# A change to a kernel

A Trainium2 kernel in Tile for eight cores. Each change is traced through the code before it is run; then its result is given, and at the end why.

## The inputs

From the reference program:

~~~python
kernel_name = 'mk_recurrent_d1_jaxref_r8_319757'
~~~

The reference program's inputs, by name, type and shape, before any split over the cores:

~~~text
L0_attn_x: bfloat16 [16, 256, 128]
L0_attn_W_re0: bfloat16 [128, 64]
L0_attn_b_re0: bfloat16 [64]
L0_attn_W_im0: bfloat16 [128, 64]
L0_attn_b_im0: bfloat16 [64]
L0_attn_W_re1: bfloat16 [128, 64]
L0_attn_b_re1: bfloat16 [64]
L0_attn_W_im1: bfloat16 [128, 64]
L0_attn_b_im1: bfloat16 [64]
L0_attn_W_gate: bfloat16 [128, 128]
L0_attn_b_gate: bfloat16 [128]
L0_ffn_Wg: bfloat16 [128, 8]
L0_ffn_bg: bfloat16 [8]
L0_ffn_W1: bfloat16 [8, 128, 512]
L0_ffn_W2: bfloat16 [8, 512, 128]
L0_ffn_W3: bfloat16 [8, 128, 512]
~~~

## The kernel

This version passes the check below.

~~~python
import ml_dtypes
import numpy as np
from concourse import bass, dve_ops, mybir
from concourse.libnrt import (
    PhysicalAddress,
    get_dma_mask_from_physical,
    logical_to_physical_core_id,
)
AF = mybir.ActivationFunctionType
OP = mybir.AluOpType
AX = mybir.AxisListType
BF = mybir.dt.bfloat16
F16 = mybir.dt.float16
F32 = mybir.dt.float32
I32 = mybir.dt.int32
U16 = mybir.dt.uint16
ET = mybir.EngineType
E, D, H = 8, 128, 512
CAP = 256
BIG = 3.38e38
RND16 = 1.5 * 2.0 ** 27
R_SC = (0.999, 0.9)
TH_SC = (0.01, 1.0)
PADC = 264
GRP = ((0, 2), (2, 4), (4, 6), (6, 8))
def input_shard_spec():
    return {"L0_attn_x": (("core_a", "core_b", "hbm"), None, None)}
def _scan_consts():
    p = np.arange(128)
    out = np.zeros((128, 4, 3, 128))
    for s in range(2):
        r, th = R_SC[s], TH_SC[s]
        for i, d in enumerate((-1, 0, 1)):
            k = 2 * (p[None, :] - p[:, None]) + d
            mag = np.where(k >= 0, 0.5 * (1 - r) * r ** np.maximum(k, 0), 0.0)
            out[:, 2 * s, i] = mag * np.cos(th * k)
            out[:, 2 * s + 1, i] = -mag * np.sin(th * k)
    return out.reshape(128, -1).astype(ml_dtypes.bfloat16)
def kernel(tc, ins, outs):
    nc = tc.nc
    out = outs[0]
    P = "L0_attn_"
    x = ins[P + "x"]
    tt_d = nc.inline_tensor(_scan_consts(), name="k_scan")
    pe, act, dve, pool, sp = nc.tensor, nc.scalar, nc.vector, nc.gpsimd, nc.sync
    with (
        tc.sbuf_pool(name="sb", bufs=1) as sb,
        tc.sbuf_pool(name="wk", bufs=5) as wk,
        tc.psum_pool(name="psa", bufs=2) as psA,
        tc.psum_pool(name="psb", bufs=3) as psB,
        tc.psum_pool(name="psy", bufs=1) as psY,
        tc.psum_pool(name="psx", bufs=1) as psX,
    ):
        x_sb = sb.tile([128, 4, 128], BF, name="x_sb")
        recv = [sb.tile([128, 8, 256], BF, name=f"recv{h}") for h in range(2)]
        ctx = tc.manual_schedule(engines={ET.PE, ET.Activation, ET.DVE, ET.Pool})
        ctx.__enter__()
        zero = sb.tile([128, 512], BF, name="zero")
        dve.memset(zero[:], 0.0)
        dif_i = sb.tile([128, 128], I32, name="dif_i")
        pool.iota(dif_i[:], [[1, 128]], base=0, channel_multiplier=-1)
        tie = sb.tile([128, 4, E], I32, name="tie")
        pool.iota(tie[:], [[0, 4], [-1, E]], base=7, channel_multiplier=0)
        e2_i = sb.tile([128, 4, E], I32, name="e2_i")
        pool.iota(e2_i[:], [[0, 4], [2, E]], base=0, channel_multiplier=0)
        eb_i = sb.tile([128, 16], I32, name="eb_i")
        pool.iota(eb_i[:], [[0, 2], [256, E]], base=0, channel_multiplier=0)
        val_i = sb.tile([128, 8], I32, name="val_i")
        pool.iota(val_i[:], [[256, 2], [0, 2], [128, 2]], base=0, channel_multiplier=1)
        it_i = sb.tile([128, 128], I32, name="it_i")
        pool.iota(it_i[:], [[0, 8], [1, 16]], base=0, channel_multiplier=0)
        col_i = sb.tile([128, 128], I32, name="col_i")
        pool.iota(col_i[:], [[16, 128]], base=0, channel_multiplier=0)
        blk_i = sb.tile([128, 8], I32, name="blk_i")
        pool.iota(blk_i[:], [[-16, 8]], base=0, channel_multiplier=1)
        eye = sb.tile([128, 128], BF, name="eye")
        dve.tensor_scalar(eye[:], dif_i[:], 0.0, None, OP.is_equal)
        cen = sb.tile([128, 128], BF, name="cen")
        dve.tensor_scalar(cen[:], dif_i[:], 0.0, 1.0 / 128, OP.is_equal, OP.subtract)
        low = sb.tile([128, 128], BF, name="low")
        dve.tensor_scalar(low[:], dif_i[:], 0.0, None, OP.is_gt)
        one = sb.tile([128, 128], BF, name="one")
        dve.memset(one[:], 1.0)
        eb = sb.tile([128, 4 * E], BF, name="eb")
        dve.tensor_copy(eb[:], e2_i[:].rearrange("p a b -> p (a b)"))
        m75 = sb.tile([128, 4 * E], BF, name="m75")
        dve.memset(m75[:], -7.5 / 128)
        eb75 = sb.tile([128, 16], F32, name="eb75")
        dve.tensor_scalar(eb75[:], eb_i[:], 7.5, None, OP.subtract)
        val = sb.tile([128, 8], F32, name="val")
        dve.tensor_copy(val[:], val_i[:])
        it16 = sb.tile([128, 128], F16, name="it16")
        dve.tensor_scalar(it16[:], it_i[:], 7.5, None, OP.subtract)
        col16 = sb.tile([128, 128], F16, name="col16")
        dve.tensor_copy(col16[:], col_i[:])
        blk_f = sb.tile([128, 8], I32, name="blk_f")
        dve.tensor_scalar(blk_f[:], blk_i[:], 4, None, OP.arith_shift_right)
        sel_i = sb.tile([128, 128], I32, name="sel_i")
        dve.tensor_scalar(sel_i[:], dif_i[:], 15, None, OP.bitwise_and)
        blk = sb.tile([128, 8], F32, name="blk")
        dve.tensor_scalar(blk[:], blk_f[:], 0.0, None, OP.is_equal)
        sel = sb.tile([128, 128], F16, name="sel")
        dve.tensor_scalar(sel[:], sel_i[:], 0.0, None, OP.is_equal)
        eye, cen, low, one = eye[:], cen[:], low[:], one[:]
        it16, col16 = it16[:], col16[:]
        with tc.collective(
            replica_groups=[list(range(8))], shared_outs=[r[:] for r in recv], sems=2
        ) as cc:
            sp.dma_start(
                out=x_sb[:].rearrange("p (b c) d -> p b (c d)", c=2),
                in_=x.rearrange("b (p c) d -> p b (c d)", c=2),
            )
            act.preload_act_table_set("sqrt_and_others")
            wg = sb.tile([128, E], BF, name="wg")
            act.dma_start(out=wg[:], in_=ins["L0_ffn_Wg"][:, :])
            bg = sb.tile([128, E], BF, name="bg")
            act.dma_start(out=bg[:], in_=ins["L0_ffn_bg"][:].partition_broadcast(128))
            wb = sb.tile([128, 4, 64], BF, name="wb")
            bb = sb.tile([128, 4, 64], BF, name="bb")
            pool.memset(bb[:], 0.0)
            names = ("re0", "im0", "re1", "im1")
            for i, nm in enumerate(names):
                pool.dma_start(out=wb[:, i, :], in_=ins[P + "W_" + nm][:, :])
            w1 = sb.tile([128, E, H], BF, name="w1")
            w3 = sb.tile([128, E, H], BF, name="w3")
            w2 = sb.tile([128, E, 4, D], BF, name="w2")
            W1, W3 = (ins["L0_ffn_" + k].rearrange("e d h -> d e h") for k in ("W1", "W3"))
            W2 = ins["L0_ffn_W2"].rearrange("e (p j) d -> p e j d", j=4)
            tt = sb.tile([128, 4, 384], BF, name="tt")
            wgate = sb.tile([128, 128], BF, name="wgate")
            bgate = sb.tile([128, 128], BF, name="bgate")
            pool.memset(bgate[:], 0.0)
            def load_w(lo, hi):
                sl = slice(lo, hi)
                sp.dma_start(out=w1[:, sl], in_=W1[:, sl])
                sp.dma_start(out=w3[:, sl], in_=W3[:, sl])
                sp.dma_start(out=w2[:, sl], in_=W2[:, sl])
            load_w(0, 1)
            load_w(1, 2)
            load_w(2, 4)
            for i, nm in enumerate(names):
                sp.dma_start(out=bb[0:1, i, :], in_=ins[P + "b_" + nm][:].unsqueeze(0))
            load_w(4, 6)
            load_w(6, 8)
            sp.dma_start(out=tt[:].rearrange("p a b -> p (a b)"), in_=tt_d[:, :])
            sp.dma_start(out=wgate[:], in_=ins[P + "W_gate"][:, :])
            sp.dma_start(out=bgate[0:1], in_=ins[P + "b_gate"][:].unsqueeze(0))
            rpe = [pe.shape_register(i) for i in range(16)]
            ract = [[act.shape_register(2 * (i % 8) + k) for k in range(2)] for i in range(16)]
            ryo = [[act.shape_register(16 + 2 * (i % 8) + k) for k in range(2)] for i in range(16)]
            rdve = [[dve.shape_register(2 * i + k) for k in range(2)] for i in range(16)]
            kpe = [pe.to_reg(1)]
            kact = [act.to_reg(v) for v in (1, 2, CAP, PADC, 0)]
            kdve = [dve.to_reg(v) for v in (1, 2, CAP, PADC)]
            why = "counts of at most 256 tokens and their prefix sums, by construction"
            def load(row, eng, mx, mn):
                return nc.values_load_multi_w_load_instructions(
                    row[0:1, :], engines=(eng,), min_val=mn, max_val=mx,
                    skip_runtime_bounds_check_because=why)[1]
            def shapes(eng, regs, k, cnt, lo_, hi_):
                for i in range(lo_, hi_, 2):
                    eng.move_shape(regs[i] + regs[i + 1],
                                   [[(k[0], cnt[j]), (s, k[1]), (k[0], k[0]), (k[0], k[0])]
                                    for j in (i, i + 1) for s in k[2:4]])
            def shapes_y(lo_, hi_):
                k = kact
                for i in range(lo_, hi_, 2):
                    act.move_shape(ryo[i] + ryo[i + 1],
                                   [[(k[0], nact[j]), (st_, k[1]), (k[0], k[0]), (k[0], k[0])]
                                    for j in (i, i + 1) for st_ in (k[4], oact[j])])
            eps = sb.tile([128, 1], F32, name="eps")
            dve.memset(eps[:], 1e-5)
            idx = [sb.tile([128, 4, 34], U16, name=f"idx{b}") for b in range(2)]
            idy = [sb.tile([128, 34], U16, name=f"idy{b}") for b in range(2)]
            yall = [sb.tile([128, 1024], BF, name=f"yall{b}") for b in range(2)]
            y_ps = [psY.tile([128, 512], F32, name=f"y_ps{k}") for k in range(2)]
            def warm(n_):
                for k in range(n_):
                    pe.matmul(y_ps[k % 2][:], zero[:, 0:128], zero[:])
            warm(4)
            rst = sb.tile([128, 2, E], F32, name="rst")
            pool.memset(rst[:], 1.0)
            pool.memset(rst[:, :, 0:1], 0.0)
            for b in range(2):
                pool.memset(idx[b][:, :, 32:34], 0)
                pool.memset(idy[b][:, 32:34], 0)
            pool.memset(yall[0][:], 0.0)
            ps_xt = psB.tile([128, 512], BF, name="ps_xt", tag="B")
            for c in range(4):
                pe.transpose(ps_xt[:, c * 128:(c + 1) * 128], x_sb[:, c, :], eye)
            ps_wg = psB.tile([128, E], F32, name="ps_wg", tag="B")
            pe.matmul(ps_wg[:], cen, wg[:])
            xt = sb.tile([128, 512], BF, name="xt")
            warm(2)
            for i in range(2):
                act.copy(xt[:, i * 256:(i + 1) * 256], ps_xt[:, i * 256:(i + 1) * 256])
            st = sb.tile([128, 4, 6], F32, name="st")
            mv = sb.tile([128, 4, 2], F32, name="mv")
            wghl = sb.tile([128, 2, E], BF, name="wghl")
            for c in range(3):
                dve.bn_stats(st[:, c, :], x_sb[:, c, :])
            dve.tensor_copy(wghl[:, 0, :], ps_wg[:])
            dve.bn_stats(st[:, 3, :], x_sb[:, 3, :])
            dve.tensor_tensor(wghl[:, 1, :], ps_wg[:], wghl[:, 0, :], OP.subtract)
            for c in range(4):
                dve.bn_aggr(mv[:, c, :], st[:, c, :])
            ps_l = psB.tile([128, 4, E], F32, name="ps_l", tag="B")
            for c in range(4):
                for k in range(2):
                    pe.matmul(ps_l[:, c, :], xt[:, c * 128:(c + 1) * 128], wghl[:, k, :],
                              start=(k == 0), stop=(k == 1))
            sd = sb.tile([128, 4, 1], F32, name="sd")
            act.activation(sd[:], mv[:, :, 1:2], AF.Sqrt, bias=eps[:])
            act.preload_act_table_set("silu_and_others")
            rstd = sb.tile([128, 4, 1], F32, name="rstd")
            dve.reciprocal(rstd[:], sd[:])
            nmr = sb.tile([128, 2], F32, name="nmr")
            xn = sb.tile([128, 4, 128], BF, name="xn")
            for c in range(2):
                pool.tensor_scalar(xn[:, c, :], x_sb[:, c, :], mv[:, c, 0:1], rstd[:, c, :],
                                   OP.subtract, OP.mult)
            l0 = sb.tile([128, 4, E], F32, name="l0")
            dve.tensor_tensor(l0[:], ps_l[:], rstd[:].to_broadcast([128, 4, E]), OP.mult)
            dve.scalar_tensor_tensor(nmr[:], mv[:, 2:4, 0], -1.0, rstd[:, 2:4, 0], OP.mult, OP.mult)
            for c in range(2, 4):
                act.activation(xn[:, c, :], x_sb[:, c, :], AF.Identity, bias=nmr[:, c - 2:c - 1],
                               scale=rstd[:, c, :])
            l1 = sb.tile([128, 4, E], F32, name="l1")
            dve.tensor_tensor(l1[:], l0[:], bg[:].unsqueeze(1).to_broadcast([128, 4, E]), OP.add)
            lg = sb.tile([128, 4, E], F32, name="lg")
            dve.scalar_tensor_tensor(lg[:].bitcast(I32), l1[:].bitcast(I32), -8, tie[:],
                                     OP.bitwise_and, OP.bitwise_or)
            m8 = sb.tile([128, 4, 8], F32, name="m8")
            for c in range(4):
                dve.max(m8[:, c, :], lg[:, c, :])
            mk = sb.tile([128, 4, E], BF, name="mk")
            dve.tensor_tensor(mk[:], lg[:], m8[:, :, 1:2].to_broadcast([128, 4, E]), OP.is_ge)
            ps_r = psB.tile([128, 4, E], F32, name="ps_r", tag="B")
            warm(5)
            pe.matmul(ps_r[:].rearrange("p c e -> p (c e)"), one, eb[:], start=True, stop=False)
            pe.matmul(ps_r[:].rearrange("p c e -> p (c e)"), one, m75[:], start=False, stop=False)
            pe.matmul(ps_r[:].rearrange("p c e -> p (c e)"), low,
                      mk[:].rearrange("p c e -> p (c e)"), start=False, stop=False)
            mk4 = mk[:].rearrange("p (b c) e -> p b c e", c=2)
            pe.matmul(ps_r[:].rearrange("p (b c) e -> p b c e", c=2)[:, :, 1, :], one,
                      mk4[:, :, 0, :], start=False, stop=True)
            ps_c = psB.tile([128, 2, E], F32, name="ps_c", tag="B")
            for c in range(2):
                pe.matmul(ps_c[:], one, mk4[:, :, c, :], start=(c == 0), stop=(c == 1))
            warm(1)
            dm = sb.tile([128, 4], F32, name="dm")
            dve.tensor_tensor(dm[:], m8[:, :, 0], m8[:, :, 1], OP.subtract)
            th = sb.tile([128, 4], F32, name="th")
            act.activation(th[:], dm[:], AF.Tanh, scale=0.5)
            oh = sb.tile([128, 2, 4, E], BF, name="oh")
            dve.tensor_tensor(
                oh[:], lg[:].unsqueeze(1).to_broadcast([128, 2, 4, E]),
                m8[:, :, 0:2].rearrange("p q k -> p k q").unsqueeze(3).to_broadcast([128, 2, 4, E]),
                OP.is_equal)
            pr = sb.tile([128, 2, 4, E], F32, name="pr")
            dve.tensor_tensor(pr[:], oh[:], ps_r[:].unsqueeze(1).to_broadcast([128, 2, 4, E]), OP.mult)
            nrow = sb.tile([1, 16], U16, name="nrow")
            dve.tensor_scalar(nrow[:], ps_c[0:1].rearrange("p b e -> p (b e)"), 1.0, None, OP.max)
            pos = sb.tile([128, 8], F32, name="pos")
            dve.tensor_reduce(pos[:], pr[:].rearrange("p k q e -> p (k q) e"), AX.X, OP.add)
            wt = sb.tile([128, 2, 4], F32, name="wt")
            dve.tensor_scalar(wt[:, 0, :], th[:], 0.5, 0.5, OP.mult, OP.add)
            hi = sb.tile([128, 8], F32, name="hi")
            dve.tensor_scalar(hi[:], pos[:], RND16, RND16, OP.add, OP.subtract)
            dve.tensor_scalar(wt[:, 1, :], th[:], -0.5, 0.5, OP.mult, OP.add)
            lo = sb.tile([128, 8], F32, name="lo")
            dve.tensor_tensor(lo[:], pos[:], hi[:], OP.subtract)
            av = sb.tile([128, 8, 128], F16, name="av")
            ob = sb.tile([128, 8, 128], F16, name="ob")
            obc = sb.tile([128, 2, 2, 32], F16, name="obc")
            xw = sb.tile([128, 2, 4, 128], BF, name="xw")
            xwt = [sb.tile([128, 512], BF, name=f"xwt{b}") for b in range(2)]
            xs = [[sb.tile([128, 516], BF, name=f"xs{b}{g}") for g in range(4)] for b in range(2)]
            def weigh(b, eng, c, k):
                q = 2 * b + c
                if eng is act:
                    act.activation(xw[:, k, q, :], xn[:, q, :], AF.Copy, scale=wt[:, k, q:q + 1])
                else:
                    eng.tensor_scalar(xw[:, k, q, :], xn[:, q, :], wt[:, k, q:q + 1], None, OP.mult)
            def weigh_t(b, pool_=psX, tag="X"):
                ps = pool_.tile([128, 2, 2, 128], BF, name="ps_xw", tag=tag)
                for c in range(2):
                    for k in range(2):
                        pe.transpose(ps[:, k, c, :], xw[:, k, 2 * b + c, :], eye)
                return ps
            KC = ((0, 0), (0, 1), (1, 0), (1, 1))
            def kq(b, k, c):
                return k * 4 + 2 * b + c
            def put(b, lo_, hi_, ps):
                dve.tensor_copy(idx[b][:, lo_:hi_, 0:32], ps[:].rearrange("p (g w) -> p g w", w=32))
            def index_a(b, sel_=KC):
                for k, c in sel_:
                    q = kq(b, k, c)
                    dve.tensor_scalar(av[:, q, :], it16, lo[:, q:q + 1], None, OP.is_equal)
            def index_b(b, lo_, hi_, sel_=KC):
                cs_ = slice(lo_ * 32, hi_ * 32)
                for k, c in sel_:
                    q = kq(b, k, c)
                    dve.tensor_scalar(ob[:, q, cs_], col16[:, cs_], hi[:, q:q + 1], val[:, q:q + 1],
                                      OP.is_equal, OP.mult)
            def index_m(b, lo_, hi_):
                ps = psX.tile([128, (hi_ - lo_) * 32], F32, name="ps_i", tag="X")
                cs_ = slice(lo_ * 32, hi_ * 32)
                for n_, (k, c) in enumerate(KC):
                    q = kq(b, k, c)
                    pe.matmul(ps[:], av[:, q, :], ob[:, q, cs_], start=(n_ == 0), stop=(n_ == 3))
                return ps
            def gather(b, lo_, hi_):
                for g in range(lo_, hi_):
                    pool.indirect_copy(xs[b][g][:], xwt[b][:], idx[b][:, g, 0:33], True)
            obq = obc[:].rearrange("p k c w -> p (k c) w")
            q0 = lambda t: t[:].rearrange("p (k b c) -> p k b c", k=2, b=2)[:, :, 0, :]
            dve.tensor_tensor(obc[:], col16[:, 0:32].unsqueeze(1).unsqueeze(1).to_broadcast([128, 2, 2, 32]),
                              q0(hi).unsqueeze(3).to_broadcast([128, 2, 2, 32]), OP.is_equal)
            weigh(0, pool, 0, 1)
            weigh(0, act, 0, 0)
            weigh(0, act, 1, 0)
            weigh(0, act, 1, 1)
            weigh(1, pool, 0, 0)
            weigh(1, pool, 0, 1)
            index_a(0)
            dve.tensor_tensor(obc[:], obc[:], q0(val).unsqueeze(3).to_broadcast([128, 2, 2, 32]), OP.mult)
            ndve = load(nrow, ET.DVE, CAP, 1)
            shapes(dve, rdve, kdve, ndve, 0, 4)
            ps_xn = psB.tile([128, 512], BF, name="ps_xn", tag="B")
            for c in range(4):
                pe.transpose(ps_xn[:, c * 128:(c + 1) * 128], xn[:, c, :], eye)
            xnt = sb.tile([128, 512], BF, name="xnt")
            warm(1)
            ps_xw0 = weigh_t(0, psA, "A")
            xv = lambda b, k: xwt[b][:].rearrange("p (k c) -> p k c", k=2)[:, k, :]
            act.copy(xv(0, 0), ps_xw0[:, 0].rearrange("p c w -> p (c w)"))
            ps_i0 = psB.tile([128, 32], F32, name="ps_i", tag="B")
            for n_, (k, c) in enumerate(KC):
                pe.matmul(ps_i0[:], av[:, kq(0, k, c), :], obq[:, n_, :], start=(n_ == 0), stop=(n_ == 3))
            put(0, 0, 1, ps_i0)
            dve.tensor_copy(xv(0, 1), ps_xw0[:, 1].rearrange("p c w -> p (c w)"))
            gather(0, 0, 1)
            weigh(1, act, 1, 0)
            weigh(1, act, 1, 1)
            npe = load(nrow, ET.PE, CAP, 1)
            for i in range(0, 16, 4):
                pe.move_shape(rpe[i:i + 4], [[(kpe[0], npe[j])] + [(kpe[0], kpe[0])] * 3 for j in range(i, i + 4)])
            nact = load(nrow, ET.Activation, CAP, 1)
            shapes(act, ract, kact, nact, 0, 4)
            act.copy(xnt[:], ps_xn[:])
            index_b(0, 1, 4)
            bt = sb.tile([128, 4, 256], BF, name="bt")
            ps_bt = {}
            def bt_mm(i, cc_):
                if cc_ == 0:
                    ps_bt[i] = psX.tile([128, 2, 256], F32, name="ps_b", tag="X")
                c = 2 * i + cc_
                pe.matmul(ps_bt[i][:, cc_, :], xnt[:, c * 128:(c + 1) * 128],
                          wb[:].rearrange("p a b -> p (a b)"), start=True, stop=False)
                pe.matmul(ps_bt[i][:, cc_, :], one, bb[:].rearrange("p a b -> p (a b)"),
                          start=False, stop=True)
            def bt_cp(i):
                act.copy(bt[:, 2 * i:2 * i + 2], ps_bt[i][:])
            h2 = sb.tile([128, 2, 256], BF, name="h2")
            ps_h = {}
            htok = sb.tile([128, 512], BF, name="htok")
            def conv(c_out, s):
                if c_out == 0 and s == 0:
                    ps_h[0] = psX.tile([128, 2, 2, 128], F32, name="ps_h", tag="X")
                btv = bt[:].rearrange("p (b c) w -> p b c w", c=2)
                n_ = 0
                for ri in range(2):
                    k = 2 * s + ri
                    for c in range(2):
                        blk_ = 1 - c + c_out
                        pe.matmul(ps_h[0][:, :, c_out, s * 64:(s + 1) * 64],
                                  tt[:, k, blk_ * 128:(blk_ + 1) * 128],
                                  btv[:, :, c, k * 64:(k + 1) * 64],
                                  start=(n_ == 0), stop=(n_ == 3))
                        n_ += 1
            def conv2():
                act.copy(htok[:], ps_h[0][:].rearrange("p b c d -> p (b c d)"))
            def h_t():
                ps_h[1] = psX.tile([128, 512], BF, name="ps_t", tag="X")
                for q in range(4):
                    pe.transpose(ps_h[1][:, q * 128:(q + 1) * 128], htok[:, q * 128:(q + 1) * 128], eye)
            def h_cp():
                act.copy(h2[:].rearrange("p b w -> p (b w)"), ps_h[1][:])
            hbg = sb.tile([128, 128], BF, name="hbg")
            tg = sb.tile([128, 2, 256], BF, name="tg")
            s_g = sb.tile([128, 2, 2, 128], BF, name="s_g")
            ps_g = {}
            def gate(b):
                if b == 0:
                    ps_g[0] = psX.tile([128, 4, 128], F32, name="ps_g", tag="X")
                for q in (2 * b, 2 * b + 1):
                    pe.matmul(ps_g[0][:, q, :], h2[:, q // 2, (q % 2) * 128:(q % 2 + 1) * 128], wgate[:],
                              start=True, stop=False)
                    pe.matmul(ps_g[0][:, q, :], one, hbg[:], start=False, stop=True)
            def gate_a():
                act.activation(tg[:].rearrange("p b w -> p (b w)"), ps_g[0][:].rearrange("p q d -> p (q d)"), AF.Tanh)
            ps_s = {}
            def gate_s(b):
                dve.scalar_tensor_tensor(s_g[:, b].rearrange("p c d -> p (c d)"), tg[:, b, :], 1.0,
                                         htok[:, b * 256:(b + 1) * 256], OP.add, OP.mult)
            dif = sb.tile([128, 2, 2, E], F32, name="dif")
            dsel = sb.tile([128, 2, 4, E], F32, name="dsel")
            dps = sb.tile([128, 8], F32, name="dps")
            cps = sb.tile([128, 8], F32, name="cps")
            cbk = sb.tile([128, 8, 8], F16, name="cbk")
            def compact(step):
                if step == -1:
                    dve.tensor_scalar(hbg[:], bgate[:], 0.5, None, OP.mult)
                elif step == 0:
                    be = lambda t: t.rearrange("p (b o e) -> p b o e", b=2, o=1).to_broadcast([128, 2, 2, E])
                    pool.tensor_tensor(dif[:], be(off[:]), be(eb75[:]), OP.subtract)
                elif step == 1:
                    pool.tensor_tensor(dsel[:], oh[:],
                                      dif[:].rearrange("p b c e -> p (b c) e").unsqueeze(1).to_broadcast([128, 2, 4, E]),
                                      OP.mult)
                elif step == 2:
                    d3 = dsel[:].rearrange("p k q e -> p (k q) e")
                    for w_ in (4, 2):
                        pool.tensor_tensor(d3[:, :, 0:w_], d3[:, :, 0:w_], d3[:, :, w_:2 * w_], OP.add)
                    pool.tensor_tensor(dps[:].unsqueeze(2), d3[:, :, 0:1], d3[:, :, 1:2], OP.add)
                elif step == 3:
                    pool.tensor_tensor(cps[:], dps[:], pos[:], OP.add)
                elif step == 4:
                    pool.tensor_tensor(cbk[:], cps[:].unsqueeze(2).to_broadcast([128, 8, 8]),
                                      blk[:].unsqueeze(1).to_broadcast([128, 8, 8]), OP.mult)
                elif step == 5:
                    ps_j = ps_s["j"] = psB.tile([128, 2, 2, 16], F32, name="ps_j", tag="B")
                    pe.matmul(ps_j[:].rearrange("p k b c -> p (k b c)"), sel[:],
                              cbk[:].rearrange("p q w -> p (q w)"))
                else:
                    ps_j = ps_s["j"]
                    for b in range(2):
                        dve.tensor_copy(idy[b][:, 0:32].rearrange("p (k c) -> p k c", k=2), ps_j[:, :, b, :])
            inc = sb.tile([128, 16], F32, name="inc")
            off = sb.tile([128, 16], F32, name="off")
            orow = sb.tile([1, 16], U16, name="orow")
            def offsets():
                dve.tensor_tensor_scan(inc[:], rst[:].rearrange("p b e -> p (b e)"),
                                       ps_c[:].rearrange("p b e -> p (b e)"), 0.0, OP.mult, OP.add)
                dve.tensor_tensor(off[:], inc[:], ps_c[:].rearrange("p b e -> p (b e)"), OP.subtract)
                dve.tensor_scalar(orow[:], off[0:1, :], float(CAP), None, OP.add)
            units = [(b, e) for b in range(2) for e in range(E)]
            hid = {}
            def up(i, jp):
                b, e = units[i]
                g = e // 2
                xe = xs[b][g][:, (e - GRP[g][0]) * CAP:(e - GRP[g][0] + 1) * CAP].shape_from_register(rpe[i])
                pa = psA.tile([128, 2, CAP], F32, name="pa", tag="A")
                pb = psB.tile([128, 2, CAP], F32, name="pb", tag="B")
                for w, pt in ((w1, pa), (w3, pb)):
                    we = w[:, e, :].rearrange("d (p j) -> d j p", j=4)
                    for jj in range(2):
                        pe.matmul(pt[:, jj, :].shape_from_register(rpe[i]), we[:, 2 * jp + jj, :], xe)
                sa = wk.tile([128, 2, PADC], BF, name="sa")
                act.activation(sa[:, :, 0:CAP].shape_from_register(ract[i][1]),
                               pa[:].shape_from_register(ract[i][0]), AF.Silu)
                hd = wk.tile([128, 2, PADC], BF, name="hd")
                dve.custom_op(dve_ops.TENSOR_MUL_SAT,
                              out=hd[:, :, 0:CAP].shape_from_register(rdve[i][1]),
                              in0=pb[:].shape_from_register(rdve[i][0]),
                              in1=sa[:, :, 0:CAP].shape_from_register(rdve[i][1]),
                              s0=BIG, s1=-BIG)
                hid[i, jp] = hd
            def down(i, jp):
                b, e = units[i]
                hd = hid.pop((i, jp))
                yp = y_ps[i % 2][:, 0:CAP]
                for jj in range(2):
                    j = 2 * jp + jj
                    pe.matmul(yp.shape_from_register(rpe[i]), w2[:, e, j, :],
                              hd[:, jj, 0:CAP].shape_from_register(rpe[i]),
                              start=(j == 0), stop=(j == 3))
                if jp == 1:
                    ready.append(i)
            ready = []
            def evac():
                while ready:
                    i = ready.pop(0)
                    act.activation(yall[units[i][0]][:].shape_from_register(ryo[i][1]),
                                   y_ps[i % 2][:].unsqueeze(1).to_broadcast([128, 2, 512]).shape_from_register(ryo[i][0]), AF.Copy)
            ygs, accs, sgs = {}, {}, {}
            def fin_gather(h):
                yg = ygs[h] = sb.tile([128, 516], BF, name=f"yg{h}")
                pool.indirect_copy(yg[:], yall[h][:, CAP:CAP + 512], idy[h][:, 0:33], True)
            def fin_acc(h):
                yg = ygs[h]
                acc = accs[h] = psB.tile([128, 2, 128], F32, name="acc", tag="B")
                pe.matmul(acc[:], eye, xn[:, 2 * h:2 * h + 2, :], start=True, stop=False)
                for c in range(2):
                    for k in range(2):
                        o = k * 256 + c * 128
                        pe.matmul(acc[:, c, :], yg[:, o:o + 128], eye, start=False, stop=(c + k == 2))
            def fin_silu(h):
                g = sgs[h] = wk.tile([128, 2, 128], BF, name="g")
                act.activation(g[:], accs[h][:], AF.Silu)
            def fin_send(h):
                g = sgs[h]
                sg = wk.tile([128, 2, 128], BF, name="sg")
                dve.tensor_tensor(sg[:], g[:], s_g[:, h], OP.mult)
                mine = sb.tile([128, 256], BF, name=f"mine{h}")
                dve.tensor_tensor(mine[:].rearrange("p (c d) -> p c d", c=2), sg[:],
                                  x_sb[:, 2 * h:2 * h + 2, :], OP.add)
                rows = out[:, :, :].rearrange("(r h) (p c) d -> h p r (c d)", h=2, c=2)[h]
                for arm in tc.SwitchCoreId([ET.Pool, ET.SP], n=256):
                    me = arm.logical % 8
                    base = arm.logical - me
                    ph = int(arm) % 128
                    if me == 0:
                        tot = 0
                        for r in range(1, 8):
                            src = logical_to_physical_core_id(base + r, arm.node_id_4, trn_type="TRN2")
                            tot += bin(get_dma_mask_from_physical(src, ph)).count("1")
                        cc.wait_entry_barrier(synchronizes=[recv[h][:]])
                        cc.wait_inc(cc.sems[h], tot, acquire=[recv[h][:]])
                        sp.dma_start(out=rows[:, 0, :], in_=mine[:])
                        sp.dma_start(out=rows[:, 1:, :], in_=recv[h][:, 1:, :])
                    else:
                        dst = logical_to_physical_core_id(base, arm.node_id_4, trn_type="TRN2")
                        pa = PhysicalAddress.from_phys(dst, node_id=arm.node_id_4)
                        cc.remote_dma(recv[h][:, me, :], mine[:], remote_sem=cc.sems[h],
                                      pid=pa.pnc, routing_id=pa.rid,
                                      dma_engine_mask=get_dma_mask_from_physical(ph, dst))
            tmp = {}
            def sh(eng, i):
                shapes(*((act, ract, kact, nact) if eng is act else (dve, rdve, kdve, ndve)), i, i + 4)
            def xw1_t():
                tmp["xw1"] = weigh_t(1, psB, "B")
            def xw1_cp():
                act.copy(xwt[1][:], tmp["xw1"][:].rearrange("p k c w -> p (k c w)"))
            def idx_m():
                tmp["i1"] = index_m(1, 0, 4)
            def idx_put():
                put(1, 0, 4, tmp["i1"])
                gather(1, 0, 1)
                for st_ in range(5):
                    compact(st_)
                gather(1, 1, 4)
            pre = {
                1: lambda: xw1_cp(),
                3: lambda: sh(dve, 4),
                4: lambda: sh(act, 4),
                5: lambda: shapes_y(4, 8),
                9: lambda: (idx_put(), sh(dve, 8)),
                10: lambda: sh(act, 8),
                12: lambda: bt_cp(0),
                13: lambda: shapes_y(8, 12),
                14: lambda: sh(dve, 12),
                15: lambda: bt_cp(1),
                16: lambda: sh(act, 12),
                18: lambda: compact(6),
                21: lambda: shapes_y(12, 16),
                20: lambda: conv2(),
                22: lambda: (h_cp(), compact(-1)),
                25: lambda: gate_a(),
                26: lambda: gate_s(0),
                27: lambda: (fin_silu(0), gate_s(1)),
                28: lambda: fin_send(0),
            }
            post = {
                0: lambda: index_a(1, KC[2:3]),
                1: lambda: index_a(1, KC[3:]),
                2: lambda: index_b(1, 0, 4, KC[:1]),
                3: lambda: index_b(1, 0, 4, KC[1:2]),
                4: lambda: index_b(1, 0, 4, KC[2:3]),
                5: lambda: index_b(1, 0, 4, KC[3:]),
                8: lambda: idx_m(),
                10: lambda: bt_mm(0, 0),
                11: lambda: bt_mm(0, 1),
                13: lambda: bt_mm(1, 0),
                14: lambda: bt_mm(1, 1),
                15: lambda: conv(0, 0),
                16: lambda: (conv(0, 1), compact(5)),
                17: lambda: conv(1, 0),
                18: lambda: conv(1, 1),
                20: lambda: (h_t(), fin_gather(0)),
                23: lambda: gate(0),
                24: lambda: gate(1),
                25: lambda: fin_acc(0),
            }
            warm(2)
            xw1_t()
            tmp["i0"] = index_m(0, 1, 4)
            index_a(1, KC[:2])
            put(0, 1, 4, tmp["i0"])
            offsets()
            gather(0, 1, 4)
            halves = [(i, jp) for i in range(len(units)) for jp in range(2)]
            LAG = 3
            for t in range(len(halves) + LAG):
                if t < len(halves):
                    i, jp = halves[t]
                    pre.get(t, lambda: None)()
                    up(i, jp)
                    post.get(t, lambda: None)()
                if t == 2:
                    oact = load(orow, ET.Activation, 768, 256)
                    shapes_y(0, 4)
                evac()
                if t >= LAG:
                    down(*halves[t - LAG])
            evac()
            fin_gather(1)
            fin_acc(1)
            fin_silu(1)
            fin_send(1)
            ctx.__exit__(None, None, None)
~~~

## The check

Each version is built for the chip and then run in the instruction-level simulator with its race detector on. The run must end, and the outputs must be finite and agree with the reference within bounds. A version can fail by a data race, a semaphore race, a deadlock, NaN or inf, wrong values, a read of memory that it has not written, or a refusal by the build. The simulator fills memory that was never written with NaN and refuses most reads of bytes that still belong to an earlier tile. Tile gives a tile its slot at its first write; tiles of one tag take their slots in the order in which the code first writes them, while other ready work may be reordered; a deadlock over slots is found when the kernel is built. The race detector takes semaphore waits and drains, with what follows from them, as order. Queue order serves between TensorE's matmuls and transposes, except in the row-tile case below; on another engine it does not order a compute instruction's write after an earlier compute instruction's read, whatever the distance. It also counts as data races, when nothing orders them, two engines on one PSUM bank and 32-partition quadrant, reads included; two matmuls from different row tiles of one tiling mode into one bank and quadrant; and two Pool instructions in which different Q7 cores both read or both write the same 16 partitions, the cores being counted from each operand's start partition. A wait on an engine's compute instruction covers its earlier compute instructions. Most reads of SBUF or PSUM bytes last written under another tensor's name are refused, padding included.

## Change 1, to the kernel above

~~~diff
--- before.py
+++ after.py
@@ -47,9 +47,9 @@
         tc.sbuf_pool(name="sb", bufs=1) as sb,
         tc.sbuf_pool(name="wk", bufs=5) as wk,
         tc.psum_pool(name="psa", bufs=2) as psA,
-        tc.psum_pool(name="psb", bufs=3) as psB,
+        tc.psum_pool(name="psb", bufs=2) as psB,
         tc.psum_pool(name="psy", bufs=1) as psY,
-        tc.psum_pool(name="psx", bufs=1) as psX,
+        tc.psum_pool(name="psx", bufs=2) as psX,
     ):
         x_sb = sb.tile([128, 4, 128], BF, name="x_sb")
         recv = [sb.tile([128, 8, 256], BF, name=f"recv{h}") for h in range(2)]
@@ -141,8 +141,8 @@
             for i, nm in enumerate(names):
                 sp.dma_start(out=bb[0:1, i, :], in_=ins[P + "b_" + nm][:].unsqueeze(0))
             load_w(4, 6)
+            sp.dma_start(out=tt[:].rearrange("p a b -> p (a b)"), in_=tt_d[:, :])
             load_w(6, 8)
-            sp.dma_start(out=tt[:].rearrange("p a b -> p (a b)"), in_=tt_d[:, :])
             sp.dma_start(out=wgate[:], in_=ins[P + "W_gate"][:, :])
             sp.dma_start(out=bgate[0:1], in_=ins[P + "b_gate"][:].unsqueeze(0))
             rpe = [pe.shape_register(i) for i in range(16)]
@@ -184,7 +184,6 @@
             for b in range(2):
                 pool.memset(idx[b][:, :, 32:34], 0)
                 pool.memset(idy[b][:, 32:34], 0)
-            pool.memset(yall[0][:], 0.0)
             ps_xt = psB.tile([128, 512], BF, name="ps_xt", tag="B")
             for c in range(4):
                 pe.transpose(ps_xt[:, c * 128:(c + 1) * 128], x_sb[:, c, :], eye)
@@ -204,7 +203,7 @@
             dve.tensor_tensor(wghl[:, 1, :], ps_wg[:], wghl[:, 0, :], OP.subtract)
             for c in range(4):
                 dve.bn_aggr(mv[:, c, :], st[:, c, :])
-            ps_l = psB.tile([128, 4, E], F32, name="ps_l", tag="B")
+            ps_l = psX.tile([128, 4, E], F32, name="ps_l", tag="X")
             for c in range(4):
                 for k in range(2):
                     pe.matmul(ps_l[:, c, :], xt[:, c * 128:(c + 1) * 128], wghl[:, k, :],
@@ -244,7 +243,7 @@
             mk4 = mk[:].rearrange("p (b c) e -> p b c e", c=2)
             pe.matmul(ps_r[:].rearrange("p (b c) e -> p b c e", c=2)[:, :, 1, :], one,
                       mk4[:, :, 0, :], start=False, stop=True)
-            ps_c = psB.tile([128, 2, E], F32, name="ps_c", tag="B")
+            ps_c = psX.tile([128, 2, E], F32, name="ps_c", tag="X")
             for c in range(2):
                 pe.matmul(ps_c[:], one, mk4[:, :, c, :], start=(c == 0), stop=(c == 1))
             warm(1)
@@ -335,7 +334,7 @@
             ps_xw0 = weigh_t(0, psA, "A")
             xv = lambda b, k: xwt[b][:].rearrange("p (k c) -> p k c", k=2)[:, k, :]
             act.copy(xv(0, 0), ps_xw0[:, 0].rearrange("p c w -> p (c w)"))
-            ps_i0 = psB.tile([128, 32], F32, name="ps_i", tag="B")
+            ps_i0 = psA.tile([128, 32], F32, name="ps_i", tag="A")
             for n_, (k, c) in enumerate(KC):
                 pe.matmul(ps_i0[:], av[:, kq(0, k, c), :], obq[:, n_, :], start=(n_ == 0), stop=(n_ == 3))
             put(0, 0, 1, ps_i0)
@@ -430,7 +429,7 @@
                     pool.tensor_tensor(cbk[:], cps[:].unsqueeze(2).to_broadcast([128, 8, 8]),
                                       blk[:].unsqueeze(1).to_broadcast([128, 8, 8]), OP.mult)
                 elif step == 5:
-                    ps_j = ps_s["j"] = psB.tile([128, 2, 2, 16], F32, name="ps_j", tag="B")
+                    ps_j = ps_s["j"] = psX.tile([128, 2, 2, 16], F32, name="ps_j", tag="X")
                     pe.matmul(ps_j[:].rearrange("p k b c -> p (k b c)"), sel[:],
                               cbk[:].rearrange("p q w -> p (q w)"))
                 else:
@@ -490,7 +489,7 @@
                 pool.indirect_copy(yg[:], yall[h][:, CAP:CAP + 512], idy[h][:, 0:33], True)
             def fin_acc(h):
                 yg = ygs[h]
-                acc = accs[h] = psB.tile([128, 2, 128], F32, name="acc", tag="B")
+                acc = accs[h] = psX.tile([128, 2, 128], F32, name="acc", tag="X")
                 pe.matmul(acc[:], eye, xn[:, 2 * h:2 * h + 2, :], start=True, stop=False)
                 for c in range(2):
                     for k in range(2):
@@ -530,7 +529,7 @@
             def sh(eng, i):
                 shapes(*((act, ract, kact, nact) if eng is act else (dve, rdve, kdve, ndve)), i, i + 4)
             def xw1_t():
-                tmp["xw1"] = weigh_t(1, psB, "B")
+                tmp["xw1"] = weigh_t(1)
             def xw1_cp():
                 act.copy(xwt[1][:], tmp["xw1"][:].rearrange("p k c w -> p (k c w)"))
             def idx_m():
@@ -538,50 +537,47 @@
             def idx_put():
                 put(1, 0, 4, tmp["i1"])
                 gather(1, 0, 1)
-                for st_ in range(5):
+                for st_ in range(3, 5):
                     compact(st_)
                 gather(1, 1, 4)
             pre = {
                 1: lambda: xw1_cp(),
                 3: lambda: sh(dve, 4),
                 4: lambda: sh(act, 4),
-                5: lambda: shapes_y(4, 8),
+                5: lambda: bt_cp(0),
+                6: lambda: shapes_y(4, 8),
+                8: lambda: bt_cp(1),
                 9: lambda: (idx_put(), sh(dve, 8)),
                 10: lambda: sh(act, 8),
-                12: lambda: bt_cp(0),
                 13: lambda: shapes_y(8, 12),
                 14: lambda: sh(dve, 12),
-                15: lambda: bt_cp(1),
-                16: lambda: sh(act, 12),
-                18: lambda: compact(6),
-                21: lambda: shapes_y(12, 16),
-                20: lambda: conv2(),
-                22: lambda: (h_cp(), compact(-1)),
+                16: lambda: conv2(),
+                17: lambda: (compact(6), sh(act, 12)),
+                20: lambda: h_cp(),
+                21: lambda: (shapes_y(12, 16), compact(-1)),
                 25: lambda: gate_a(),
-                26: lambda: gate_s(0),
-                27: lambda: (fin_silu(0), gate_s(1)),
+                26: lambda: (gate_s(0), fin_silu(0)),
+                27: lambda: gate_s(1),
                 28: lambda: fin_send(0),
             }
             post = {
                 0: lambda: index_a(1, KC[2:3]),
                 1: lambda: index_a(1, KC[3:]),
-                2: lambda: index_b(1, 0, 4, KC[:1]),
-                3: lambda: index_b(1, 0, 4, KC[1:2]),
-                4: lambda: index_b(1, 0, 4, KC[2:3]),
-                5: lambda: index_b(1, 0, 4, KC[3:]),
+                2: lambda: (index_b(1, 0, 4, KC[:1]), bt_mm(0, 0)),
+                3: lambda: (index_b(1, 0, 4, KC[1:2]), bt_mm(0, 1)),
+                4: lambda: (index_b(1, 0, 4, KC[2:3]), bt_mm(1, 0)),
+                5: lambda: (index_b(1, 0, 4, KC[3:]), bt_mm(1, 1)),
                 8: lambda: idx_m(),
-                10: lambda: bt_mm(0, 0),
-                11: lambda: bt_mm(0, 1),
-                13: lambda: bt_mm(1, 0),
-                14: lambda: bt_mm(1, 1),
-                15: lambda: conv(0, 0),
-                16: lambda: (conv(0, 1), compact(5)),
-                17: lambda: conv(1, 0),
-                18: lambda: conv(1, 1),
-                20: lambda: (h_t(), fin_gather(0)),
-                23: lambda: gate(0),
-                24: lambda: gate(1),
-                25: lambda: fin_acc(0),
+                11: lambda: conv(0, 0),
+                12: lambda: conv(0, 1),
+                13: lambda: conv(1, 0),
+                14: lambda: conv(1, 1),
+                15: lambda: compact(5),
+                18: lambda: h_t(),
+                20: lambda: fin_gather(0),
+                22: lambda: gate(0),
+                23: lambda: gate(1),
+                24: lambda: fin_acc(0),
             }
             warm(2)
             xw1_t()
@@ -590,6 +586,8 @@
             put(0, 1, 4, tmp["i0"])
             offsets()
             gather(0, 1, 4)
+            for st_ in range(3):
+                compact(st_)
             halves = [(i, jp) for i in range(len(units)) for jp in range(2)]
             LAG = 3
             for t in range(len(halves) + LAG):
~~~

### Trace

1. The diff, hunk by hunk.
 - Pools: `psb` drops from 3 to 2 buffers and `psx` rises from 1 to 2.
 - `tt` load: moves ahead of `load_w(6, 8)` on SP.
 - `pool.memset(yall[0][:], 0.0)` is removed.
 - `ps_l`, `ps_c`, `ps_j`, `acc`: move from tag "B" to tag "X".
 - `ps_i0`: moves from tag "B" to tag "A".
 - `xw1_t`: `weigh_t(1, psB, "B")` becomes `weigh_t(1)`, that is psX, tag "X".
 - `idx_put`: keeps `compact(3)` and `compact(4)`; steps 0 to 2 move after `gather(0, 1, 4)`.
 - `pre`/`post`: `bt_mm`, `bt_cp`, `conv`, `compact(5)`, `compact(6)`, `h_t`, `h_cp`, `gate`, `fin_acc(0)` and others move to other trips.

2. PSUM space. Tags A 2, B 2, X 2, plus `y_ps0` and `y_ps1` at one each, give 8 banks. Before, the sum was 2 + 3 + 1 + 2 = 8. The largest X tiles, `ps_b`, `ps_h` and `ps_g`, hold 512 fp32 values, 2 KiB, one bank. The PSUM page of the Trainium skill gives 8 banks of 2 KiB, so it fits exactly.

3. The `yall[0]` memset: does `fin_gather(0)` meet unwritten columns? It reads `yall[0][:, 256:768]`. `evac` writes each unit twice: at column 0 and at `oact`, which is prefix + 256. The eight counts of one b sum to 2 x 256 = 512, so the second copies tile 256 to 767. An expert with zero tokens is clamped to one column; the next expert's later write covers it, or it falls at column 768. Unit 7 is halves 14 and 15; `down` on half 15 runs at t = 18, its `evac` at t = 19, and `fin_gather(0)` at post 20. Every column has a writer first, as for `yall[1]`, which never had a memset.

4. `compact(0..2)` early: `off` is written in `offsets()`, a line or two before; `eb75`, `oh` and `pos` are older. Steps 3 and 4 read `dps` later on Pool. All operands are SBUF, so Pool may take them. The dependencies are tracked by Tile.

5. Conv and bt order: `bt_mm` 2 to 5, `bt_cp(0)` pre 5, `bt_cp(1)` pre 8, `conv` 11 to 14, `conv2` pre 16, `h_t` post 18, `h_cp` pre 20, `gate` 22 and 23, `gate_a` pre 25. `hbg` is written by `compact(-1)` at pre 21, before `gate(0)` at post 22. Each producer precedes its consumer.

6. Tag B, two slots: `ps_xt`, `ps_wg`, `ps_r`, `ps_xn`, then 32 `pb`. `ps_r` takes a slot after the `act.copy` to `xt` or the reads of `ps_wg`; `ps_xn` likewise. `pb` of half 0 and half 1 need `ps_r` (read by `pr`) and `ps_xn` (read by `act.copy(xnt[:], ps_xn[:])`), both written above the loop. A middle `pb`, half 10, needs half 8, whose custom op is in `up(4, 0)`. Half 31 needs half 29. All releases precede the takers.

7. Tag A: `ps_xw0` is read by `act.copy(xv(0, 0), ...)` and `dve.tensor_copy(xv(0, 1), ...)`; `ps_i0` by `put(0, 0, 1, ps_i0)`. Both readers stand before the first `pa`, so this tag closes.

8. Tag X, two slots, in order of first write: `ps_l`, `ps_c`, `ps_xw` of `xw1_t`, `ps_i` of `index_m(0, 1, 4)`, `ps_b` twice, `ps_i` at t = 8, and so on. `ps_l` takes slot 0 and is last read by `l0`. `ps_c` takes slot 1. `ps_xw` takes slot 0, which is free after `l0`. Which slot is then left for `ps_i`?

9. Readers of `ps_c`: `nrow`, and in `offsets()` both `dve.tensor_tensor_scan(inc[:], ..., ps_c[:]...)` and `dve.tensor_tensor(off[:], inc[:], ps_c[:]..., OP.subtract)`. A slot is given up only after all accessors, so `ps_c` lives until that subtract. The code's order is `xw1_t()`, `tmp["i0"] = index_m(0, 1, 4)`, `index_a(1, KC[:2])`, `put(0, 1, 4, tmp["i0"])`, `offsets()`. `offsets()` stands after `put`, and both are on DVE.

10. Reader of `ps_xw`: `xw1_cp`, in `pre` at t = 1, on Activation. Ahead of it on Activation is the Silu of `up(0, 0)` at t = 0, which reads `pa`, and PE writes that `pa` after `index_m(0, 1, 4)`.

11. So slot 0 needs: `ps_i` matmul, then `up(0, 0)` matmuls on PE, then Silu, then `xw1_cp`, then release. That release comes only after the matmul that waits for it. Slot 1 needs: `ps_i` matmul, then `put` on DVE (it reads `ps_i`), then `offsets()` on DVE, then release. That too depends on the waiting matmul. Neither slot can become free.

12. Could the order be relaxed so that `offsets()` runs before `put`? The block is under `tc.manual_schedule(engines={ET.PE, ET.Activation, ET.DVE, ET.Pool})`, which names DVE, PE and Activation, so the written order stands on all three. Data alone would allow `offsets()` earlier; the declared schedule does not.

13. Does the unchanged kernel show the same cycle? There `ps_c` and `ps_xw` were in tag B with three slots, and `ps_i` of `index_m(0, 1, 4)` was the first tile of tag X, which had its own bank. `ps_xw` could take a slot left by `ps_xn` or `ps_i0`, both read earlier. The change puts the two long-lived tiles and `ps_i` into one tag of two.

14. Later X tiles, briefly: `ps_b` at t = 2 and t = 4 would follow `xw1_cp` and `put`; `acc` at t = 24 coexists with `ps_g`, read at pre 25. No further cycle there, but the first stands before them.

15. Weighing: steps 3 to 7 close. Steps 8 to 12 give a slot cycle between PE, DVE and Activation that does not depend on data or timing. It is met when the kernel is built and its slots are assigned, before any value is computed. The forecast is a deadlock at the first write of `ps_i` in `index_m(0, 1, 4)`.

Verdict before the run: it deadlocks (chance of passing: 4 in 100).

### Result

The version deadlocked.

~~~text
concourse.bass_interp.DeadlockException: Deadlock detected!
Tile ps_i_521 (needed by I-522, InstMatmult from kernel.py::310) is waiting for a slot of tag 'X' of pool 'psx' (bufs=2); all of that tag's slots are held by ps_c_316, ps_xw_516.
If the tiles on a line above must be live at the same time, raise bufs= for their tag or give some of them another tag.
Core 0, ins I-523, InstMatmult from kernel.py::310 deadlocked waiting for instruction I-522, InstMatmult from kernel.py::310 to start in instruction I-523
Core 0, ins I-524, InstMatmult from kernel.py::310 deadlocked waiting for instruction I-523, InstMatmult from kernel.py::310 to start in instruction I-524
Core 0, ins I-528, InstTensorCopy from kernel.py::294 deadlocked waiting for instruction I-525, InstMatmult from kernel.py::310 to complete in instruction I-528
Core 0, ins I-529, InstTensorScalarPtr from kernel.py::443 deadlocked waiting for instruction I-528, InstTensorCopy from kernel.py::294 to start in instruction I-529
Core 0, ins I-530, InstTensorTensor from kernel.py::445 deadlocked waiting for instruction I-529, InstTensorScalarPtr from kernel.py::443 to complete in instruction I-530
Core 0, ins I-531, InstTensorScalarPtr from kernel.py::446 deadlocked waiting for instruction I-530, InstTensorTensor from kernel.py::445 to complete in instruction I-531
Core 0, ins I-532, InstIndirectCopy from kernel.py::314 deadlocked waiting for instruction I-528, InstTensorCopy from kernel.py::294 to complete in instruction I-532
Core 0, ins I-533, InstIndirectCopy from kernel.py::314 deadlocked waiting for instruction I-528, InstTensorCopy from kernel.py::294 to complete in instruction I-533
Core 0, ins I-533, InstIndirectCopy from kernel.py::314 deadlocked waiting for instr
~~~

## Trying a fix

Steps 9 to 11 found it: I-522, line 310, is the first write of ps_i_521 in index_m(0, 1, 4); ps_c_316 and ps_xw_516 hold both slots of 'X', and I-529 and I-530 in offsets() follow the put, I-528. Calling offsets() before index_m frees ps_c's slot.

~~~diff
--- before.py
+++ after.py
@@ -582,8 +582,8 @@
             warm(2)
             xw1_t()
+            offsets()
             tmp["i0"] = index_m(0, 1, 4)
             index_a(1, KC[:2])
             put(0, 1, 4, tmp["i0"])
-            offsets()
             gather(0, 1, 4)
             for st_ in range(3):
~~~

offsets() needs only rst and ps_c, so its subtract can release ps_c without waiting for ps_i. Both ps_b tiles then follow put and xw1_cp; ps_i of t = 8 follows bt_cp(0), ps_h bt_cp(1), ps_j the second put, and acc coexists only with ps_g. Bank total stays 8. The remaining risk is a fault hidden so far, in the removed yall[0] memset or the moved compact steps; their coverage and order recount as sound. Chance of passing: 88 in 100.

The patched version passed the check.

The run confirms that calling `offsets()` before `index_m(0, 1, 4)` cures the fault; the patched version was not run on a chip. All of change 1's pool sizes, tags and moves stay. Given up is freedom in the order: the `ps_i` matmuls now wait for the `off` subtract, and `put(0, 1, 4, tmp["i0"])` stands behind the three DVE instructions of `offsets()`. The call could also stand ahead of `xw1_t()`.

## Why change 1 failed

The rule comes from the check's text and the message: a tile takes its slot at its first write, and that slot must first be released by every access to its holder. Before the change, `ps_c` and this `ps_xw` were in tag B with three slots, and `ps_i` was the first tile of X, so its matmuls waited for neither reader.

On a chip. The build stops while the instructions are being ordered, so no program exists and nothing reaches a chip.

The trace in hindsight. Steps 8 to 11 decided it. One detail in step 4 is false: only `compact(3)` reads `dps`, while `compact(4)` reads `cps` and `blk`. Nothing rests on it, since both steps run on Pool and the dependencies are tracked either way. Step 12 rested on reading `tc.manual_schedule` as keeping the written order, whose code is not printed; the message supports it for DVE. The message as printed has no line for the `xw1_cp` branch, so that half rests on the code. The patched version keeps the rest of change 1 and every tile's tag, so its pass also covers the closed doubts of steps 3 to 7 and 14 in the simulator, with `offsets()` called earlier.

To carry over. When a change alters the tiles or the slot count of a tag, list that tag's tiles in first-write order. For each new tile, check that a slot is free, or that all accesses to at least one tile holding a slot at that point can finish without waiting for the new tile, be it through data, through another slot or through an engine's kept order. A tile whose slot has already passed to a later tile no longer counts: `ps_l` was read early enough, but `ps_xw` already held its slot.
